# A change to a kernel

A Trainium2 kernel in raw Bass. Each change is traced through the code before it is run; then its result is given, and at the end why.

## The inputs

From the reference program:

~~~python
kernel_name = 'mk_perceiver_d1_seqx_r8_d3f6a2'
~~~

The reference program's inputs, by name, type and shape:

~~~text
x: float32 [1, 128, 512]
ctx_4096: float32 [1, 2048, 512]
mask_BxSxS2_ff0: float32 [1, 128, 2048]
L0_xattn_wq: float32 [512, 4096]
L0_xattn_wk: float32 [512, 1024]
L0_xattn_wv: float32 [512, 1024]
L0_xattn_wo: float32 [4096, 512]
L0_attn_in_proj_w: float32 [18560, 512]
L0_attn_conv_w: float32 [10240, 1, 4]
L0_attn_conv_b: float32 [10240]
L0_attn_dt_bias: float32 [128]
L0_attn_A_log: float32 [128]
L0_attn_D: float32 [128]
L0_attn_norm_weight: float32 [8192]
L0_attn_out_proj_w: float32 [512, 8192]
L0_ffn_weight_quantized: int32 [131072]
L0_ffn_weight_scales: float32 [512, 32]
L0_ffn_weight_zero_points: int32 [512, 32]
L0_ffn_bias: float32 [512]
~~~

## The kernel

This version passes the check below. Parts that the changes do not touch are left out, as marked.

~~~python
from contextlib import ExitStack
import numpy as np
import concourse.bass as bass
from concourse import mybir
F32 = mybir.dt.float32
F32R = mybir.dt.float32r
F16 = mybir.dt.float16
I32 = mybir.dt.int32
ALU = mybir.AluOpType
ACT = mybir.ActivationFunctionType
X_AXIS = mybir.AxisListType.X
P = 128
DM = 512
KC = DM // P
SK = 2048
KB = SK // 512
KT = SK // P
G = 8
HG = 4
# ... lines 20 to 22 left out
HC = 8
PH = 64
NS = 128
MH = 128
TAPS = 4
BCC = 4
XT_TILES = INTER // P + 4 * BCC
NG = 8
QG = 32
PAIRS = (slice(0, KC // 2), slice(KC // 2, KC))
HALF_STEPS = KT // 2
HALVES = (slice(0, DM // 2), slice(DM // 2, DM))
EPS = 1e-5
HALF_SCALE = 2.0 ** 15
# ... lines 37 to 42 stand in the diff
def keep_wait_apart(eng):
    eng.nop(nofuse=True)
def build(nc, x, mask, ctx_t, rope_k_cos, rope_k_sin, rope_q_cos, rope_q_sin, wk, wv, wq, wo, w_dt, w_bc,
          w_hs, w_gate, w_out, conv_w, conv_b, dt_bias, a_log, d_skip, norm_w, q_packed, q_scale, q_zero,
          q_bias, out):
    with ExitStack() as whole:
        def sb(name, shape, dt=F32, scope=whole):
            return scope.enter_context(nc.sbuf_tensor(name, shape, dt))
        xres = sb("xres", [P, DM])
        for_q = ExitStack()
        qx_lo = sb("qx_lo", [P, KC, P], F32R, for_q)
        qx_hi = sb("qx_hi", [P, KC, P], F32R, for_q)
        for_q.close()
        xn = sb("xn", [P, DM])
# ... lines 57 to 99 left out
        wqo_hi = sb("wqo_hi", [P, KC, 512], F32R, attn)
# ... lines 101 to 105 left out
        wqo_raw = sb("wqo_raw", [P, KC, 512], F32, arriving)
# ... lines 107 to 109 left out
        wqo_lo = sb("wqo_lo", [P, KC, 512], F32R, attn)
# ... lines 111 to 124 left out
        attn_hi = sb("attn_hi", [P, HG, P], F32R, output)
        attn_lo = sb("attn_lo", [P, HG, P], F32R, output)
# ... lines 127 to 202 left out
        bank = [whole.enter_context(nc.psum_tensor(f"bank{i}", [P, 512], F32)) for i in range(8)]
        ring_a = bank[0:4]
        ring_b = bank[4:6]
        pv_bank, oq_bank = bank[6], bank[7]
        last_pv_bank = [pv_bank, ring_a[1]]
# ... lines 208 to 211 left out
        head_out_bank = [ring_a[0], ring_a[1], pv_bank, oq_bank]
# ... lines 213 to 227 left out
        names = """consts_ready rounded_ready mask_in bias_in wk_in wv_in
            wq_in wo_in out_stored xres_half_added norm_stats norm_agg norm_eps norm_rstd xn_ready xnT_mm xnT_ready
            qx_hi_ready qx_lo_ready first_wq_hi first_wq_lo wq_hi_ready wq_lo_ready wo_hi_ready wo_lo_ready
            attn_hi_ready attn_lo_ready ctx_hi_ready ctx_lo_ready wk_hi_ready wk_lo_ready wv_hi_ready wv_lo_ready
# ... lines 232 to 251 left out
        def _(sp):
# ... lines 253 to 256 left out
            def load_rope_k(b):
                blk = slice(b * 512, (b + 1) * 512)
                sp.dma_start(cos_k[:, blk], rope_k_cos[:, blk]).then_inc(rope_k_in[b], 16)
                sp.dma_start(sin_k[:, blk], rope_k_sin[:, blk]).then_inc(rope_k_in[b], 16)
            for i, two in enumerate(PAIRS):
                sp.dma_start(ctx_raw[:, 0, two, :], ctx_t[:, two, 0:512]).then_inc(first_ctx_in[i], 16)
            sp.dma_start(wqo_raw[:, :, :], wq[0]).then_inc(s["wq_in"], 16)
# ... lines 264 to 275 left out
            sp.dma_start(wqo_raw[:, :, :], wq[1]).then_inc(s["wq_in"], 16)
# ... lines 277 to 280 left out
            def turn_low(g, h):
                sp.wait_ge(s["low_half_ready"], HG * g + h + 1)
                keep_wait_apart(sp)
                sp.dma_start_transpose(halves[:, h, 1, :].rearrange("p (t q) -> p t q", q=P), halves[:, h, 0, :])\
                    .then_inc(turned_low[h % 2], 16)
            def turn_high(g, h):
                sp.wait_ge(turned_low[h % 2], 32 * g + 16 * (h // 2 + 1))
                keep_wait_apart(sp)
                sp.dma_start_transpose(halves[:, h, 0, :].rearrange("p (t q) -> p t q", q=P), high_half[h])\
                    .then_inc(s["turned_high"], 16)
            def reload_mask(g):
                sp.wait_ge(s["turned_high"], 16 * HG * (g + 1))
                sp.dma_start(mask_sb[:, :], mask).then_inc(s["mask_in"], 16)
# ... lines 294 to 320 stand in the diff
                sp.dma_start(decay[:, slot, :, :].rearrange("p h l -> p (h l)"),
                             decay_rows[c, :].partition_broadcast(P)).then_inc(decay_in[slot], 16)
            sp.wait_ge(s["vproj_ready"], KB * G)
            sp.dma_start(packed[:, :, :], q_packed).then_inc(s["dequant_in"], 16)
            sp.dma_start(scale_sb[:, :, :], q_scale).then_inc(s["dequant_in"], 16)
            sp.dma_start(zero_sb[:, :, :], q_zero).then_inc(s["dequant_in"], 16)
            for i in range(2):
                sp.dma_start(w_gate_sb[:, i, :, :], w_bc[i]).then_inc(gate_in[i], 16)
            sp.dma_start(w_dt_sb[:, :, :], w_dt).then_inc(s["small_in"], 16)
            for dst, src in ((dtb_bc, dt_bias), (alog_bc, a_log), (d_bc, d_skip)):
                sp.dma_start(dst[:, :], src.partition_broadcast(P)).then_inc(s["small_in"], 16)
            sp.dma_start(cw[:, :, :], conv_w).then_inc(s["small_in"], 16)
            sp.dma_start(cb[:, :], conv_b).then_inc(s["small_in"], 16)
# ... lines 334 to 339 left out
            sp.wait_ge(s["scores_ready"], HG * KB * G)
# ... lines 341 to 378 left out
            for i, cols in enumerate(HALVES):
                sp.wait_ge(s["ffn_added"], i + 1)
                sp.dma_start(out[:, cols], xres[:, cols]).then_inc(s["out_stored"], 16)
            sp.wait_ge(s["out_stored"], 32)
        @block.tensor
        def _(pe):
# ... lines 385 to 414 left out
            def project_q(g):
                if first_head(g):
                    pe.wait_ge(s["qx_lo_ready"], 1)
                for c in range(KC):
# ... lines 419 to 422 left out
                    last = pairs(oq_bank[:, :], qx_hi[:, c, :], qx_lo[:, c, :], wqo_hi[:, c, :], wqo_lo[:, c, :],
# ... lines 424 to 433 left out
            def project_qk_and_first_v(g):
# ... lines 435 to 440 left out
                project_v_block(g, 0)
            def project_v_block(g, b):
                if b == 0:
                    pe.wait_ge(s["wv_lo_ready"], g + 1)
                if not first_head(g):
                    pe.wait_ge(s["krope_mul"], KB * g + b + 1)
                elif b == 2:
                    pe.wait_ge(s["krope_mul"], 1)
                elif b == 3:
                    pe.wait_ge(s["v_copied"], 1)
                dst = first_v_bank[b] if first_head(g) else ring_a[b]
                for c in range(KC):
                    last = pairs(dst[:, :], wv_hi[:, c, :], wv_lo[:, c, :],
                                 ctx_hi[:, c, b * 512:(b + 1) * 512], ctx_lo[:, c, b * 512:(b + 1) * 512],
                                 c == 0, c == KC - 1)
                last.then_inc(s["vproj_ready"], 1)
            def transpose_v_block(g, b):
                pe.wait_ge(s["v_copied"], KB * g + b + 1)
                if b == 0:
                    pe.wait_ge(s["qT_lo_ready"], g + 1)
                if b >= 2:
                    pe.wait_ge(s["v_lo_ready"], KB * g + b - 1)
                for t in range(4):
                    dst = ring_b[b % 2][:, t * P:(t + 1) * P]
                    if first_head(g):
                        last = pe.transpose(dst, first_v[b][:, t * P:(t + 1) * P], ident[:, :])
                    else:
                        last = pe.transpose(dst.bitcast(F32R), rope_b_r[:, b % 2, t * P:(t + 1) * P], ident_r[:, :])
                last.then_inc(s["vT_mm"], 1)
# ... lines 470 to 476 left out
                                pe.wait_ge(s["xres_ready"], HG * g + 16 - HG + b + 1)
                            pe.wait_ge(s["k_lo_ready"], KB * g + b + 1)
                            pe.wait_ge(s["v_copied"], KB * g + b + 1)
                        else:
                            pe.wait_ge(s["scores_masked"], HG * KB * g + j - KB + 1)
                        pairs(ring_a[b][:, :], qT_hi[:, h, :], qT_lo[:, h, :], k_hi[:, b * 512:(b + 1) * 512],
                              k_lo[:, b * 512:(b + 1) * 512], True, True).then_inc(s["scores_ready"], 1)
                    if h == 0:
                        transpose_v_block(g, KB - 1)
            def spread_inverse_sums(hi, lo):
                pe.matmul(oq_bank[:, :].rearrange("p (h t) -> p h t", h=HG), ones_r[:, :], hi, start=True, stop=False)
                pe.matmul(oq_bank[:, :].rearrange("p (h t) -> p h t", h=HG), ones_r[:, :], lo, start=False, stop=True)\
                    .then_inc(s["bcast_mm"], 1)
# ... lines 490 to 501 stand in the diff
                    pe.wait_ge(s["probs_ready"], HG * (G - 1) + 2)
                    pe.wait_ge(s["v_lo_ready"], KB * G)
                elif u == HALF_STEPS:
                    pe.wait_ge(s["probs_ready"], HG * G - 1)
                    pe.wait_ge(s["last_exp"], KB)
                if u >= 2:
                    pe.wait_ge(s["pt_lo_ready"], KT * (G - 1) + u - 1)
                for j in range(4):
                    last = pe.transpose(ring_b[(u + 1) % 2][:, j * P:(j + 1) * P].bitcast(F32R),
                                        probs_r[:, 2 * pair + j % 2, (tile + j // 2) * P:(tile + j // 2 + 1) * P],
                                        ident_r[:, :])
                last.then_inc(s["pT_mm"], 1)
            def last_values(u):
                pair, step = u // HALF_STEPS, u % HALF_STEPS
                pe.wait_ge(s["pt_lo_ready"], KT * (G - 1) + u + 1)
                for j in range(2):
                    tile, cols = 2 * step + j, HALVES[j]
                    last = pairs(last_pv_bank[pair][:, 0:DM // 2], v_hi[:, tile, :], v_lo[:, tile, :],
                                 pt_hi[u % 3][:, cols], pt_lo[u % 3][:, cols], tile == 0, tile == KT - 1)
                if step == HALF_STEPS - 1:
# ... lines 522 to 528 stand in the diff
                if pair == 1:
                    last.then_inc(s["half_mm"], 1)
            def attend_last():
                for u in range(KT):
                    if u == 2:
                        pe.wait_ge(s["scores_masked"], HG * KB * G - KB + 1)
                        turn_identity(16, ring_a[0])
                    last_transpose(u)
                    if u == LAST_SPREAD:
                        pe.wait_ge(s["rounded_ready"], 1)
                        pe.wait_ge(s["diag_ready"], 1)
                        spread_inverse_sums(last_diag_hi, last_diag_lo)
                    if u >= 2:
                        last_values(u - 2)
                last_values(KT - 2)
                pe.wait_ge(s["wo_lo_ready"], G)
                last_project_out(0, 0)
                last_values(KT - 1)
                last_project_out(0, 1)
                turn_identity(6, ring_a[2])
                last_project_out(1, 0)
# ... lines 550 to 558 stand in the diff
            pe.wait_ge(s["rounded_ready"], 2)
            transpose_norm(1)
            turn_identity(14, bank[4])
            project_k_block(0, 0)
            project_q(0)
            project_k_block(0, 1)
            project_v_block(0, 0)
            transpose_q(0)
            project_k_block(0, 2)
            project_v_block(0, 1)
            project_v_block(0, 2)
            transpose_v_block(0, 0)
            project_k_block(0, 3)
            transpose_v_block(0, 1)
            project_v_block(0, 3)
            transpose_v_block(0, 2)
            with pe.Fori(0, G - 1) as g:
# ... lines 576 to 583 stand in the diff
            scores(G - 1)
            attend_last()
            transpose_norm(2)
            turn_identity(6, bank[4])
            pe.wait_ge(s["xnT_ready"], 1)
            pe.wait_ge(s["small_in"], 112)
            for c in range(KC):
                last = pe.matmul(dt_bank[:, 0:MH], xnT[:, c, :], w_dt_sb[:, c, :], start=c == 0, stop=c == KC - 1)
            last.then_inc(s["dt_mm"], 1)
            def project_transposed(dst, w, done):
                for t in range(4):
                    for c in range(KC):
                        last = pe.matmul(dst[:, t * P:(t + 1) * P], w[:, c, t * P:(t + 1) * P], xnT[:, c, :],
                                         start=c == 0, stop=c == KC - 1)
# ... lines 598 to 621 left out
            def last_out(i, half):
                n = CH // 2 - 1
                hi, lo = ((y_gT_hi, y_gT_lo), (y_last_hi, y_last_lo))[i]
                dst, cols = (bank[6], bank[0])[half], HALVES[half]
# ... lines 626 to 628 left out
                for t in range(4):
                    pe.wait_ge(s["ygT_lo_ready"], 4 * (2 * n + i) + t + 1)
                    last = pairs(dst[:, 0:DM // 2], hi[:, t, :], lo[:, t, :], w_out_hi[:, i, t, cols],
                                 w_out_lo[:, i, t, cols], i == 0 and t == 0, i == 1 and t == 3)
# ... lines 633 to 712 left out
            for g in range(G):
# ... lines 714 to 734 left out
            transpose_norm(3)
            for dst, cols in zip((bank[5], bank[0]), HALVES):
                for c in range(KC):
                    pe.wait_ge(s["xnT_ready"], 2 + c // 2)
                    pe.wait_ge(s["wT_ready"], c + 1)
                    last = pe.matmul(dst[:, 0:DM // 2], xnT[:, c, :], wT[:, c, cols], start=c == 0, stop=c == KC - 1)
                last.then_inc(s["ffn_mm"], 1)
        @block.scalar
        def _(act):
            def wq_high(g):
                act.wait_ge(s["wq_in"], 16 * (g + 1))
                act.activation(wqo_hi[:, :, :], wqo_raw[:, :, :], ACT.Copy).then_inc(s["wq_hi_ready"], 1)
            def wo_high(g):
                act.wait_ge(s["wo_in"], 16 * (g + 1))
                act.activation(wqo_hi[:, :, :], wqo_raw[:, :, :], ACT.Copy).then_inc(s["wo_hi_ready"], 1)
            def attn_high(g):
                act.wait_ge(s["pv_step"], KT * (g + 1))
                act.activation(attn_hi[:, :, :].rearrange("p h t -> p (h t)"), pv_bank[:, :], ACT.Copy)\
                    .then_inc(s["attn_hi_ready"], 1)
            def q_high(g):
                act.wait_ge(s["qT_mm"], g + 1)
                act.activation(qT_hi[:, :, :].rearrange("p h t -> p (h t)"), ring_b[0][:, :], ACT.Copy)\
                    .then_inc(s["qT_hi_ready"], 1)
            def k_high(g, b):
                act.wait_ge(s["krope_add"], KB * g + b + 1)
                act.activation(k_hi[:, b * 512:(b + 1) * 512], rope_a[:, (b + 1) % 2, :], ACT.Copy)\
                    .then_inc(s["k_hi_ready"], 1)
            def q_and_k_high(g):
                k_high(g, 0)
                q_high(g)
                k_high(g, 1)
                wo_high(g - 1)
                k_high(g, 2)
                k_high(g, 3)
            def exps_and_halves(g):
                for h in range(HG):
                    act.wait_ge(s["neg_max_ready"], HG * g + h + 1)
                    act.activation(probs[:, h, :], probs[:, h, :], ACT.Exp, bias=neg_max[:, h:h + 1],
                                   accum_out=row_sum[:, h:h + 1]).then_inc(s["probs_ready"], 1)
                    act.wait_ge(s["probs_ready"], HG * g + h + 1)
                    if h == 2:
                        act.wait_ge(s["scores_masked"], HG * KB * (g + 1))
                    act.activation(high_half[h], probs[:, h, :], ACT.Copy, scale=HALF_SCALE)\
                        .then_inc(s["high_half_ready"], 1)
            def turned_high_parts(g):
                for t in range(KT):
                    if t == 0:
                        act.wait_ge(s["turned_high"], 16 * HG * (g + 1))
                    if t == 2:
                        act.wait_ge(s["k_lo_ready"], KB * (g + 2))
                    if t >= 3:
# ... lines 786 to 791 stand in the diff
                            .then_inc(s["inverse_ready"], 1)
                v_copy(g + 1, 1)
            def v_copy(g, b):
                act.wait_ge(s["vproj_ready"], KB * g + max(b, 2 * (b % 2)) + 1)
                act.wait_ge(s["krope_add"], KB * g + KB)
                if b == 1:
                    act.wait_ge(s["pv_step"], KT * g - 1)
                if b >= 2:
                    act.wait_ge(s["vT_mm"], KB * g + b - 1)
                act.activation(rope_b[:, b % 2, :], ring_a[b][:, :], ACT.Copy).then_inc(s["v_copied"], 1)
            def v_high(g, b):
                act.wait_ge(s["vT_mm"], KB * g + b + 1)
                act.activation(v_hi[:, 4 * b:4 * b + 4, :].rearrange("p t d -> p (t d)"), ring_b[b % 2][:, :],
                               ACT.Copy).then_inc(s["v_hi_ready"], 1)
            def v_rest(g):
# ... lines 807 to 813 stand in the diff
                h, blk = HG - 1, slice(b * 512, (b + 1) * 512)
                act.activation(probs[:, h, blk], probs[:, h, blk], ACT.Exp, bias=neg_max[:, h:h + 1],
                               accum_out=block_max[:, h, b:b + 1]).then_inc(s["last_exp"], 1)
            def last_exps():
                for h in range(HG - 1):
                    act.wait_ge(s["neg_max_ready"], HG * (G - 1) + h + 1)
                    act.activation(probs[:, h, :], probs[:, h, :], ACT.Exp, bias=neg_max[:, h:h + 1],
                                   accum_out=row_sum[:, h:h + 1]).then_inc(s["probs_ready"], 1)
            def last_attn_high(pair):
                act.wait_ge(s["attn_out_ready"], pair + 1)
                act.activation(attn_hi[:, 2 * pair:2 * pair + 2, :].rearrange("p h t -> p (h t)"),
                               probs[:, 1, 256 * pair:256 * (pair + 1)], ACT.Copy).then_inc(s["attn_hi_ready"], 1)
            def last_pt_high():
                for u in range(KT):
                    if u == 2:
                        act.wait_ge(s["k_lo_ready"], KB * G)
                    if u % 2 == 1 and u // 2 < KB:
                        if u == 1:
                            act.wait_ge(s["neg_max_ready"], HG * G)
                        last_exp_block(u // 2)
                    act.wait_ge(s["pT_mm"], u + 1)
                    act.activation(pt_hi[u % 3], ring_b[(u + 1) % 2][:, :], ACT.Copy).then_inc(s["pt_hi_ready"], 1)
                    if u == LAST_SPREAD:
                        act.wait_ge(s["bcast_mm"], 1)
                        act.activation(probs[:, 2, 0:512], oq_bank[:, :], ACT.Copy).then_inc(s["bcast_ready"], 1)
                    if u == KT - 2:
                        last_attn_high(0)
            def ctx_high(b, pieces=slice(0, KC)):
                act.activation(ctx_hi[:, pieces, b * 512:(b + 1) * 512], ctx_raw[:, b, pieces, :], ACT.Copy)\
# ... lines 843 to 846 left out
            act.activation(qx_hi[:, :, :].rearrange("p c t -> p (c t)"), oq_bank[:, :], ACT.Copy)\
# ... lines 848 to 851 left out
            for two, done in zip(PAIRS, (s["first_wq_hi"], s["wq_hi_ready"])):
                act.activation(wqo_hi[:, two, :], wqo_raw[:, two, :], ACT.Copy).then_inc(done, 1)
# ... lines 854 to 856 left out
            def first_v_copy(b):
                act.wait_ge(s["vproj_ready"], b + 1)
                act.wait_ge(s["ctx_lo_ready"], 2 * b + 2)
                act.activation(first_v[b], first_v_bank[b][:, :], ACT.Copy).then_inc(s["v_copied"], 1)
# ... lines 861 to 871 left out
            v_high(0, 0)
            k_high(0, 2)
            v_high(0, 1)
# ... lines 875 to 877 left out
            act.activation(rope_b[:, 1, :], first_v_bank[KB - 1][:, :], ACT.Copy).then_inc(s["v_copied"], 1)
            v_high(0, 2)
            with act.Fori(0, G - 1) as g:
                v_high(g, KB - 1)
# ... lines 882 to 887 left out
            v_high(G - 1, KB - 1)
# ... lines 889 to 892 left out
            act.activation(xnT[:, :, :].rearrange("p c t -> p (c t)"), oq_bank[:, :], ACT.Copy)\
                .then_inc(s["xnT_ready"], 1)
            act.wait_ge(s["xnT_ready"], 1)
            act.activation(xnT_hi[:, :, :], xnT[:, :, :], ACT.Copy).then_inc(s["xnT_hi_ready"], 1)
            act.wait_ge(s["small_in"], 112)
            act.activation(alog_bc[:, :], alog_bc[:, :], ACT.Exp).then_inc(s["neg_a"], 1)
            act.activation(same_step_bank[:, :].rearrange("p (h l) -> p h l", h=4),
                           ident[:, :].unsqueeze(1).broadcast_to([P, 4, P]), ACT.Copy).then_inc(s["same_step_ready"], 1)
# ... lines 901 to 904 left out
            for i in range(BCC):
# ... lines 906 to 914 left out
                if i == 2:
                    act.wait_ge(gate_in[0], 32)
                    act.activation(w_gate_hi[:, :, :], w_gate_sb[:, 0, :, :], ACT.Copy)\
# ... lines 918 to 923 left out
            def gate_high(n, i):
                act.wait_ge(gate_in[i], 16 * n + 32)
                act.activation(w_gate_hi[:, :, :], w_gate_sb[:, i, :, :], ACT.Copy).then_inc(s["gate_hi_ready"], 1)
            def out_high(n, i):
# ... lines 928 to 932 left out
                act.activation(w_out_hi[:, i, :, :], w_out_sb[:, i, :, :], ACT.Copy).then_inc(s["wout_hi_ready"], 1)
# ... lines 934 to 990 left out
            act.activation(squares[:, :], hs_bank(0, 1)[:, :], ACT.Copy).then_inc(s["second_hs_copied"], 1)
# ... lines 992 to 1000 left out
            def wT_copy(c):
                act.wait_ge(s["wT_mm"], c + 1)
                act.activation(wT[:, c, :], bank[1 + c][:, :], ACT.Copy).then_inc(s["wT_ready"], 1)
            for c in range(KC - 1):
                wT_copy(c)
            for half, cols in enumerate(HALVES):
                act.wait_ge(s["xnT_mm"], 3 + half)
                act.activation(xnT[:, PAIRS[half], :].rearrange("p c t -> p (c t)"),
                               (oq_bank, bank[6])[half][:, cols], ACT.Copy).then_inc(s["xnT_ready"], 1)
            wT_copy(KC - 1)
        @block.vector
        def _(dve):
            def half_stats(n, half):
                if n > 1:
                    dve.wait_ge(s["xres_half_added"], 2 * (n - 2) + half + 1)
                dve.bn_stats(stats[:, half, :], xres[:, HALVES[half]]).then_inc(s["norm_stats"], 1)
            def layer_norm(n, meanwhile=None):
# ... lines 1018 to 1022 left out
                dve.tensor_scalar(xn[:, :], xres[:, :], mean_var[:, 0:1], rstd[:, 0:1], ALU.subtract, ALU.mult)\
                    .then_inc(s["xn_ready"], 1)
            def k_rotate(g, b):
                blk, slot = slice(b * 512, (b + 1) * 512), (b + 1) % 2
# ... lines 1027 to 1041 left out
            def q_rotate(g):
                dve.wait_ge(s["qproj_ready"], g + 1)
                q = oq_bank[:, :].rearrange("p (h two d) -> p h two d", h=HG, two=2)
                qb = rope_b[:, 0, :].rearrange("p (h two d) -> p h two d", h=HG, two=2)
# ... lines 1046 to 1052 left out
                dve.tensor_tensor(rope_a[:, 0, :], rope_a[:, 0, :], rope_b[:, 0, :], ALU.add)\
                    .then_inc(s["qrope_add"], 1)
            def q_low(g):
                dve.wait_ge(s["qT_hi_ready"], g + 1)
                dve.tensor_tensor(qT_lo[:, :, :].rearrange("p h t -> p (h t)"), ring_b[0][:, :],
                                  qT_hi[:, :, :].rearrange("p h t -> p (h t)").bitcast(F32), ALU.subtract)\
                    .then_inc(s["qT_lo_ready"], 1)
            def low_half(g, h):
                dve.wait_ge(s["high_half_ready"], HG * g + h + 1)
                dve.scalar_tensor_tensor(halves[:, h, 0, :], probs[:, h, :], HALF_SCALE, high_half[h], ALU.mult,
                                         ALU.subtract).then_inc(s["low_half_ready"], 1)
            def q_and_k(g):
                low_half(g - 1, 0)
                low_half(g - 1, 1)
# ... lines 1067 to 1074 stand in the diff
            def v_low(g, b):
                dve.wait_ge(s["v_hi_ready"], KB * g + b + 1)
                dve.tensor_tensor(v_lo[:, 4 * b:4 * b + 4, :].rearrange("p t d -> p (t d)"), ring_b[b % 2][:, :],
                                  v_hi[:, 4 * b:4 * b + 4, :].rearrange("p t d -> p (t d)").bitcast(F32),
                                  ALU.subtract).then_inc(s["v_lo_ready"], 1)
            def row_max(g, h):
                dve.wait_ge(s["scores_masked"], HG * KB * g + KB * (h + 1))
                dve.tensor_reduce(neg_max[:, h:h + 1], block_max[:, h, :], X_AXIS, ALU.max, negate=True)\
                    .then_inc(s["neg_max_ready"], 1)
            def mask_scores(g):
                for h in range(HG):
                    for b in range(KB):
                        dve.wait_ge(s["mask_in"], 16 * (g + 1))
                        dve.wait_ge(s["scores_ready"], HG * KB * g + KB * h + b + 1)
# ... lines 1089 to 1095 left out
                    if h == 0:
                        v_low(g, KB - 1)
                row_max(g, HG - 1)
            first_three, fourth = slice(0, HG - 1), slice(HG - 1, HG)
# ... lines 1100 to 1102 left out
            def last_split_inverse(heads, count):
# ... lines 1104 to 1106 left out
                dve.tensor_tensor(inv_lo[:, heads], inv_sum[:, heads], inv_hi[:, heads].bitcast(F32), ALU.subtract)\
# ... lines 1108 to 1112 left out
            def last_sums_step(t):
                if t == 2:
                    dve.wait_ge(s["probs_ready"], HG * G - 1)
                    last_invert(first_three, G)
# ... lines 1117 to 1123 left out
                if t == 8:
                    dve.wait_ge(s["last_exp"], KB)
                    dve.tensor_reduce(row_sum[:, fourth], block_max[:, HG - 1, :], X_AXIS, ALU.add)\
                        .then_inc(s["last_sum_ready"], 1)
                    dve.wait_ge(s["last_sum_ready"], 1)
                    last_invert(fourth, G + 1)
                if t == 9:
                    last_split_inverse(fourth, 2)
                if t == 10:
                    last_diagonal(last_diag_hi, fourth, inv_sum)
                    dve.wait_ge(s["inv_lo_ready"], 2)
                    last_diagonal(last_diag_lo, fourth, inv_lo).then_inc(s["diag_ready"], 1)
            def last_scale_out(pair):
                two = slice(256 * pair, 256 * (pair + 1))
                dve.wait_ge(s["bcast_ready"], 1)
                dve.wait_ge(s["pv_ready"], 1 + pair)
                dve.tensor_tensor(probs[:, 1, two], last_pv_bank[pair][:, 0:DM // 2], probs[:, 2, two], ALU.mult)\
                    .then_inc(s["attn_out_ready"], 1)
            def last_attn_low(pair):
                two = slice(2 * pair, 2 * pair + 2)
                dve.wait_ge(s["attn_hi_ready"], G + pair)
                dve.tensor_tensor(attn_lo[:, two, :].rearrange("p h t -> p (h t)"),
                                  probs[:, 1, 256 * pair:256 * (pair + 1)],
                                  attn_hi[:, two, :].rearrange("p h t -> p (h t)").bitcast(F32), ALU.subtract)\
                    .then_inc(s["attn_lo_ready"], 1)
            def inverse_sums(g):
                dve.wait_ge(s["probs_ready"], HG * (g + 1))
                if not (isinstance(g, int) and g == 0):
                    dve.wait_ge(s["qT_mm"], g + 2)
                dve.reciprocal(inv_sum, row_sum[:, :]).then_inc(s["inv_sum_ready"], 1)
            def turned_low_parts(g):
                for t in range(KT):
                    if t == 0:
                        for low in turned_low:
                            dve.wait_ge(low, 32 * (g + 1))
                        dve.wait_ge(s["turned_high"], 16 * HG * (g + 1))
                    if t >= 3:
                        dve.wait_ge(s["pv_step"], KT * g + t - 2)
                    dve.tensor_copy(pt_lo[t % 3].rearrange("p (h q) -> p h q", h=HG), halves[:, :, 1, t * P:(t + 1) * P])\
# ... lines 1163 to 1168 stand in the diff
                    dve.tensor_tensor(pt_lo[t % 3], ring_b[(t + 1) % 2][:, :], pt_hi[t % 3].bitcast(F32), ALU.subtract)\
                        .then_inc(s["pt_lo_ready"], 1)
                    last_sums_step(t)
                    if t == KT - 3:
                        last_scale_out(0)
                    if t == KT - 2:
                        last_attn_low(0)
            def add_head(g, h):
                dve.wait_ge(s["oproj_ready"], HG * g + h + 1)
                dve.wait_ge(s["xres_ready"], 16 + HG * g + h)
# ... lines 1179 to 1188 stand in the diff
            layer_norm(1)
            def ctx_low(b, i, pieces=slice(0, KC)):
                dve.wait_ge(s["ctx_hi_ready"], i)
                dve.tensor_tensor(ctx_lo[:, pieces, b * 512:(b + 1) * 512], ctx_raw[:, b, pieces, :],
                                  ctx_hi[:, pieces, b * 512:(b + 1) * 512].bitcast(F32), ALU.subtract)\
                    .then_inc(s["ctx_lo_ready"], 1)
            def first_k_rotate(b):
                dve.wait_ge(rope_k_in[b], 64 if b == 0 else 32)
                k_rotate(0, b)
            ctx_low(0, 1, PAIRS[0])
            dve.wait_ge(s["qx_hi_ready"], 1)
            dve.tensor_tensor(qx_lo[:, :, :].rearrange("p c t -> p (c t)"), oq_bank[:, :],
                              qx_hi[:, :, :].rearrange("p c t -> p (c t)").bitcast(F32), ALU.subtract)\
                .then_inc(s["qx_lo_ready"], 1)
            ctx_low(0, 2, PAIRS[1])
            for two, high, low in zip(PAIRS, ("first_wq_hi", "wq_hi_ready"), ("first_wq_lo", "wq_lo_ready")):
                dve.wait_ge(s[high], 1)
                dve.tensor_tensor(wqo_lo[:, two, :], wqo_raw[:, two, :], wqo_hi[:, two, :].bitcast(F32), ALU.subtract)\
# ... lines 1207 to 1210 left out
            q_rotate(0)
            ctx_low(2, 5, PAIRS[0])
            ctx_low(2, 6, PAIRS[1])
            first_k_rotate(0)
            q_low(0)
            first_k_rotate(1)
            ctx_low(3, 7)
            first_k_rotate(2)
            v_low(0, 0)
            first_k_rotate(3)
            v_low(0, 1)
            v_low(0, 2)
            with dve.Fori(0, G - 1) as g:
                mask_scores(g)
# ... lines 1225 to 1233 stand in the diff
                v_low(g + 1, 2)
            def low_digits():
                dve.wait_ge(s["dequant_in"], 48)
                dve.tensor_scalar(digits[:, :, :, 0], packed[:, :, :], 15, None, ALU.bitwise_and)\
                    .then_inc(s["digits_ready"], 1)
            def high_digits():
                dve.tensor_scalar(digits[:, :, :, 1], packed[:, :, :], 4, None, ALU.arith_shift_right)\
                    .then_inc(s["digits_ready"], 1)
            def subtract_zeros(rows):
                dve.wait_ge(s["digits_ready"], 2)
                for o in rows:
                    dve.tensor_tensor(levels[:, o, :].rearrange("p (g k) -> p g k", g=QG),
                                      digits[:, o, :, :].rearrange("p (g k) two -> p g (k two)", g=QG),
                                      zero_sb[:, o, :].unsqueeze(2).broadcast_to([P, QG, DM // QG]), ALU.subtract)\
                        .then_inc(s["digits_off"], 1)
            mask_scores(G - 1)
# ... lines 1250 to 1252 left out
            for half, src in enumerate((oq_bank, bank[0])):
                cols = HALVES[half]
                dve.wait_ge(s["half_mm"], half + 1)
                dve.tensor_tensor(xres[:, cols], xres[:, cols], src[:, 0:DM // 2], ALU.add)\
# ... lines 1257 to 1268 left out
            dve.tensor_tensor(xnT_lo[:, :, :], xnT[:, :, :], xnT_hi[:, :, :].bitcast(F32), ALU.subtract)\
# ... lines 1270 to 1323 left out
            def ygT_low(n, i, last_chunk=False):
                c = 2 * n + i
                for t in range(4):
# ... lines 1327 to 1329 left out
                    dve.scalar_tensor_tensor(lo[:, t, :], ygT_bank(t, c)[:, t * P:(t + 1) * P],
                                             nw[:, bass.ds(4 * c + t, 1)], hi[:, t, :].bitcast(F32),
                                             ALU.mult, ALU.subtract).then_inc(s["ygT_lo_ready"], 1)
# ... lines 1333 to 1414 left out
            for half, src in enumerate((bank[6], bank[0])):
                cols = HALVES[half]
                dve.wait_ge(s["half_mm"], half + 3)
                dve.scalar_tensor_tensor(xres[:, cols], src[:, 0:DM // 2], group_scale[:, 0:1], xres[:, cols],
# ... lines 1419 to 1423 left out
            dve.tensor_scalar(xn[:, :], xres[:, :], mean_var[:, 0:1], None, ALU.subtract).then_inc(s["xn_ready"], 1)
# ... lines 1425 to 1429 left out
            for half, src in enumerate((bank[5], bank[0])):
                cols = HALVES[half]
                dve.wait_ge(s["ffn_mm"], half + 1)
                dve.scalar_tensor_tensor(xres[:, cols], src[:, 0:DM // 2], rstd[:, 0:1], xres[:, cols], ALU.mult,
                                         ALU.add).then_inc(s["ffn_added"], 1)
        @block.gpsimd
        def _(pool):
            def norm_scale(n):
                pool.wait_ge(s["norm_agg"], n)
                pool.tensor_scalar(var_eps[:, :], mean_var[:, 1:2], EPS, None, ALU.add).then_inc(s["norm_eps"], 1)
                pool.wait_ge(s["norm_eps"], n)
                pool.tensor_tensor(rstd[:, :], var_eps[:, :], half_neg[:, :], ALU.pow).then_inc(s["norm_rstd"], 1)
            def split_weight(raw, hi, lo, arrived, hi_done, lo_done, g):
                pool.wait_ge(arrived, 16 * (g + 1))
                keep_wait_apart(pool)
                pool.tensor_copy(hi[:, :, :], raw[:, :, :]).then_inc(hi_done, 1)
# ... lines 1446 to 1453 stand in the diff
                                       ALU.subtract)\
                        .then_inc(s["k_lo_ready"], 1)
            def split_wk(g):
                split_weight(wk_raw, wk_hi, wk_lo, s["wk_in"], s["wk_hi_ready"], s["wk_lo_ready"], g)
            def split_wv(g):
                split_weight(wv_raw, wv_hi, wv_lo, s["wv_in"], s["wv_hi_ready"], s["wv_lo_ready"], g)
            def wqo_low(hi_ready, done, g):
# ... lines 1461 to 1466 stand in the diff
            pool.tensor_copy(ones_r[:, :], ones[:, :]).then_inc(s["rounded_ready"], 1)
            pool.affine_select(out=ident[:, :], in_=ones[:, :], compare_op=ALU.is_equal, fill=0.0, base=0,
                               pattern=[[-1, P]], channel_multiplier=1).then_inc(s["consts_ready"], 1)
            pool.wait_ge(s["consts_ready"], 3)
            pool.tensor_copy(ident_r[:, :], ident[:, :]).then_inc(s["rounded_ready"], 1)
            norm_scale(1)
            split_wk(0)
            split_wv(0)
            k_low(0)
            with pool.Fori(1, G) as g:
# ... lines 1477 to 1484 stand in the diff
                pool.wait_ge(s["wout_hi_ready"], 2 * n + i + 1)
                pool.tensor_tensor(w_out_lo[:, i, :, :], w_out_sb[:, i, :, :], w_out_hi[:, i, :, :].bitcast(F32),
                                   ALU.subtract).then_inc(s["wout_lo_ready"], 1)
            def gate_low(n, i):
                pool.wait_ge(s["gate_hi_ready"], 2 * n + i + 1)
                pool.tensor_tensor(w_gate_lo[:, i, :, :], w_gate_sb[:, i, :, :], w_gate_hi[:, :, :].bitcast(F32),
                                   ALU.subtract).then_inc(s["gate_lo_ready"], 1)
            def last_gate_low():
                pool.wait_ge(s["gate_hi_ready"], CH)
                for two in PAIRS:
                    pool.tensor_tensor(w_gate_lo[:, 1, two, :], w_gate_sb[:, 1, two, :],
                                       w_gate_hi[:, two, :].bitcast(F32), ALU.subtract).then_inc(s["last_gate_lo"], 1)
            def group_norm(n):
# ... lines 1498 to 1509 left out
            pool.tensor_tensor(w_gate_lo[:, 0, :, :], w_gate_sb[:, 0, :, :], w_gate_hi[:, :, :].bitcast(F32),
                               ALU.subtract).then_inc(s["first_gate_lo"], 1)
# ... lines 1512 to 1554 left out
def kernel(**inputs):
# ... lines 1556 to 1561 left out
    gate_end, hs_end, bc_end = INTER, 2 * INTER, 2 * INTER + 2 * G * NS
    k_cos, k_sin, q_cos, q_sin = _rope_tables()
    laid = {
# ... lines 1565 to 1571 left out
        "wo": a["L0_xattn_wo"].reshape(G, HG, DH, DM).transpose(0, 2, 1, 3),
# ... lines 1573 to 1597 left out
~~~

## The check

Each version is built for the chip and then run in the instruction-level simulator with its race detector on. The run must end, and the outputs must be finite and agree with the reference within bounds. A version can fail by a data race, a semaphore race, a deadlock, NaN or inf, wrong values, a read of memory that it has not written, or a refusal by the build. The simulator fills memory that was never written with NaN and refuses most reads of bytes that still belong to an earlier tile. The race detector takes semaphore waits and drains, with what follows from them, as order. Queue order serves between TensorE's matmuls and transposes, except in the row-tile case below; on another engine it does not order a compute instruction's write after an earlier compute instruction's read, whatever the distance. It also counts as data races, when nothing orders them, two engines on one PSUM bank and 32-partition quadrant, reads included; two matmuls from different row tiles of one tiling mode into one bank and quadrant; and two Pool instructions in which different Q7 cores both read or both write the same 16 partitions, the cores being counted from each operand's start partition. A wait on an engine's compute instruction covers its earlier compute instructions. Most reads of SBUF or PSUM bytes last written under another tensor's name are refused, padding included.

## Change 1, to the kernel above

~~~diff
--- before.py
+++ after.py
@@ -37,6 +37,7 @@
 LOWEST = -3.4028234663852886e38
 SUM_STEPS = (1, 3)
 LAST_SPREAD = 12
+VALUE_TURN = 6
 def at_least(eng, sem, count):
     if not isinstance(count, int) or count > 0:
         eng.wait_ge(sem, count)
@@ -294,27 +295,28 @@
             def turn_first_heads(g):
                 turn_low(g, 0)
                 turn_low(g, 1)
+                turn_high(g, 0)
+                turn_high(g, 1)
                 sp.wait_ge(s["qproj_ready"], g + 2)
                 sp.dma_start(wqo_raw[:, :, :], wo[g]).then_inc(s["wo_in"], 16)
-                turn_high(g, 0)
-                turn_high(g, 1)
+            def turn_last_heads(g):
                 turn_low(g, 2)
+                turn_low(g, 3)
                 turn_high(g, 2)
-            def turn_last_head(g):
-                turn_low(g, 3)
                 turn_high(g, 3)
-                reload_mask(g)
             with sp.Fori(2, G) as g:
                 turn_first_heads(g - 2)
+                turn_last_heads(g - 2)
                 sp.wait_ge(s["kproj_ready"], KB * g)
                 sp.dma_start(wk_raw[:, :, :], wk[g]).then_inc(s["wk_in"], 16)
-                turn_last_head(g - 2)
+                reload_mask(g - 2)
                 sp.wait_ge(s["vproj_ready"], KB * g)
                 sp.dma_start(wv_raw[:, :, :], wv[g]).then_inc(s["wv_in"], 16)
                 sp.wait_ge(s["oproj_ready"], HG * (g - 1))
                 sp.dma_start(wqo_raw[:, :, :], wq[g]).then_inc(s["wq_in"], 16)
             turn_first_heads(G - 2)
-            turn_last_head(G - 2)
+            turn_last_heads(G - 2)
+            reload_mask(G - 2)
             sp.wait_ge(s["oproj_ready"], HG * (G - 1))
             sp.dma_start(wqo_raw[:, :, :], wo[G - 1]).then_inc(s["wo_in"], 16)
             def load_decay(c, slot):
@@ -490,12 +492,15 @@
             def attend(g):
                 project_v_block(g + 1, 1)
                 project_v_block(g + 1, 2)
+                project_v_block(g + 1, 3)
                 pe.wait_ge(s["v_lo_ready"], KB * (g + 1))
                 for t in range(KT):
                     pe.wait_ge(s["pt_hi_ready"], KT * g + t + 1)
                     pe.wait_ge(s["pt_lo_ready"], KT * g + t + 1)
                     pairs(pv_bank[:, :], v_hi[:, t, :], v_lo[:, t, :], pt_hi[t % 3], pt_lo[t % 3], t == 0, t == KT - 1)\
                         .then_inc(s["pv_step"], 1)
+                    if t == VALUE_TURN:
+                        transpose_v_block(g + 1, 0)
             def last_transpose(u):
                 pair, tile = u // HALF_STEPS, 2 * (u % HALF_STEPS)
                 if u == 0:
@@ -522,7 +527,7 @@
                     last.then_inc(s["pv_ready"], 1)
             def last_project_out(pair, half):
                 dst, cols = (oq_bank, bank[0])[half], HALVES[half]
-                pe.wait_ge(s["attn_lo_ready"], G + pair)
+                pe.wait_ge(s["attn_lo_ready"], 2 * (G - 1) + pair + 1)
                 for h in (2 * pair, 2 * pair + 1):
                     last = pairs(dst[:, 0:DM // 2], attn_hi[:, h, :], attn_lo[:, h, :], wqo_hi[:, h, cols],
                                  wqo_lo[:, h, cols], h == 0, h == HG - 1)
@@ -550,9 +555,9 @@
                 last_project_out(1, 1)
             def project_out(g):
                 pe.wait_ge(s["wo_lo_ready"], g + 1)
-                pe.wait_ge(s["attn_lo_ready"], g + 1)
                 pe.wait_ge(s["inverse_ready"], g + 1)
                 for h in range(HG):
+                    pe.wait_ge(s["attn_lo_ready"], 2 * g + h // 2 + 1)
                     pairs(head_out_bank[h][:, :], attn_hi[:, h, :], attn_lo[:, h, :], wqo_hi[:, h, :],
                           wqo_lo[:, h, :], True, True).then_inc(s["oproj_ready"], 1)
             pe.wait_ge(s["consts_ready"], 3)
@@ -576,8 +581,6 @@
                 scores(g)
                 project_qk_and_first_v(g + 1)
                 attend(g)
-                transpose_v_block(g + 1, 0)
-                project_v_block(g + 1, 3)
                 transpose_v_block(g + 1, 1)
                 project_out(g)
                 transpose_v_block(g + 1, 2)
@@ -786,6 +789,8 @@
                         act.wait_ge(s["pv_step"], KT * g + t - 2)
                     act.activation(pt_hi[t % 3].rearrange("p (h q) -> p h q", h=HG), halves[:, :, 0, t * P:(t + 1) * P],
                                    ACT.Copy).then_inc(s["pt_hi_ready"], 1)
+                    if t == VALUE_TURN + 2:
+                        v_high(g + 1, 0)
                     if t == SUM_STEPS[1]:
                         act.wait_ge(s["inv_sum_ready"], g + 1)
                         act.activation(inverse[:, :], inv_sum, ACT.Copy, scale=1.0 / HALF_SCALE)\
@@ -807,7 +812,8 @@
                 for b in range(KB - 1):
                     if b == 0:
                         attn_high(g - 1)
-                    v_high(g, b)
+                    else:
+                        v_high(g, b)
                     if b + 2 < KB:
                         v_copy(g, b + 2)
             def last_exp_block(b):
@@ -1067,8 +1073,8 @@
                 k_rotate(g, 0)
                 q_rotate(g)
                 low_half(g - 1, 2)
+                low_half(g - 1, 3)
                 k_rotate(g, 1)
-                low_half(g - 1, 3)
                 k_rotate(g, 2)
                 q_low(g)
                 k_rotate(g, 3)
@@ -1163,6 +1169,8 @@
                         .then_inc(s["pt_lo_ready"], 1)
                     if t == SUM_STEPS[0]:
                         inverse_sums(g)
+                    if t == VALUE_TURN + 4:
+                        v_low(g + 1, 0)
             def last_pt_low():
                 for t in range(KT):
                     dve.wait_ge(s["pt_hi_ready"], KT * (G - 1) + t + 1)
@@ -1179,10 +1187,12 @@
                 dve.scalar_tensor_tensor(xres[:, :], head_out_bank[h][:, :], inverse[:, h:h + 1], xres[:, :], ALU.mult,
                                          ALU.add).then_inc(s["xres_ready"], 1)
             def attn_low(g):
-                dve.wait_ge(s["attn_hi_ready"], g + 1)
-                dve.tensor_tensor(attn_lo[:, :, :].rearrange("p h t -> p (h t)"), pv_bank[:, :],
-                                  attn_hi[:, :, :].rearrange("p h t -> p (h t)").bitcast(F32), ALU.subtract)\
-                    .then_inc(s["attn_lo_ready"], 1)
+                for pair, cols in enumerate(HALVES):
+                    two = slice(2 * pair, 2 * pair + 2)
+                    dve.wait_ge(s["attn_hi_ready"], g + 1)
+                    dve.tensor_tensor(attn_lo[:, two, :].rearrange("p h t -> p (h t)"), pv_bank[:, cols],
+                                      attn_hi[:, two, :].rearrange("p h t -> p (h t)").bitcast(F32), ALU.subtract)\
+                        .then_inc(s["attn_lo_ready"], 1)
             dve.wait_ge(s["xres_ready"], 16)
             half_stats(1, 0)
             half_stats(1, 1)
@@ -1225,9 +1235,8 @@
                 q_and_k(g + 1)
                 turned_low_parts(g)
                 attn_low(g)
-                v_low(g + 1, 0)
+                v_low(g + 1, 1)
                 add_head(g, 0)
-                v_low(g + 1, 1)
                 add_head(g, 1)
                 add_head(g, 2)
                 add_head(g, 3)
@@ -1446,8 +1455,8 @@
                 pool.wait_ge(hi_done, g + 1)
                 pool.tensor_tensor(lo[:, :, :], raw[:, :, :], hi[:, :, :].bitcast(F32), ALU.subtract)\
                     .then_inc(lo_done, 1)
-            def k_low(g):
-                for b in range(KB):
+            def k_low(g, blocks=range(KB)):
+                for b in blocks:
                     blk = slice(b * 512, (b + 1) * 512)
                     pool.wait_ge(s["k_hi_ready"], KB * g + b + 1)
                     pool.tensor_tensor(k_lo[:, blk], rope_a[:, (b + 1) % 2, :], k_hi[:, blk].bitcast(F32),
@@ -1461,6 +1470,14 @@
                 pool.wait_ge(hi_ready, g + 1)
                 pool.tensor_tensor(wqo_lo[:, :, :], wqo_raw[:, :, :], wqo_hi[:, :, :].bitcast(F32), ALU.subtract)\
                     .then_inc(done, 1)
+            def wo_low_quarters(g, quarters):
+                for h in quarters:
+                    if h == 0:
+                        pool.wait_ge(s["wo_hi_ready"], g + 1)
+                    last = pool.tensor_tensor(wqo_lo[:, h, :], wqo_raw[:, h, :], wqo_hi[:, h, :].bitcast(F32),
+                                              ALU.subtract)
+                    if h == HG - 1:
+                        last.then_inc(s["wo_lo_ready"], 1)
             pool.memset(half_neg[:, :], -0.5).then_inc(s["consts_ready"], 1)
             pool.memset(ones[:, :], 1.0).then_inc(s["consts_ready"], 1)
             pool.wait_ge(s["consts_ready"], 2)
@@ -1477,8 +1494,10 @@
                 split_wk(g)
                 wqo_low(s["wq_hi_ready"], s["wq_lo_ready"], g)
                 split_wv(g)
-                k_low(g)
-                wqo_low(s["wo_hi_ready"], s["wo_lo_ready"], g - 1)
+                k_low(g, range(2))
+                wo_low_quarters(g - 1, range(2))
+                k_low(g, range(2, KB))
+                wo_low_quarters(g - 1, range(2, HG))
             split_weight(wqo_raw, wqo_hi, wqo_lo, s["wo_in"], s["wo_hi_ready"], s["wo_lo_ready"], G - 1)
             norm_scale(2)
             def out_low(n, i):
~~~

### Trace

1. Hunks in diff order.
 - New constant VALUE_TURN = 6.
 - SP: `turn_high` of heads 0 and 1 goes before the wo load; lows 2 and 3 go before highs 2 and 3; the wk load comes after all turns, then the mask reload. Touches halves, wqo_raw, wk_raw, mask_sb, turned_low, turned_high.
 - PE `attend`: V block 3 projected up front into ring_a[3]; V block 0 transposed into ring_b[0] after step 6.
 - PE `last_project_out` and `project_out`: new attn_lo_ready counts. The PE loop drops the two moved calls.
 - ACT: `v_high(g + 1, 0)` at t = 8; `v_rest` skips v_high for b = 0.
 - DVE: `low_half(g - 1, 3)` goes before `k_rotate(g, 1)`; `v_low(g + 1, 0)` at t = 10; `attn_low` becomes two halves; `v_low(g + 1, 1)` goes before add_head 0.
 - Pool: k_low takes a range of blocks; wo_low is split into quarters and interleaved with it.

2. SP turns: can two transposes share a count ambiguously? turned_low[0] takes heads 0 and 2, turned_low[1] heads 1 and 3. For g = 0, `turn_high(0)` waits for 16 and `turn_high(1)` for 16, both before `turn_low(2)` is issued, so only one DMA at a time is in flight on each semaphore. Heads 2 and 3 then use different semaphores and wait for 32 each. For g = 3 the values are 112 and 128. Every printed waiter on turned_high asks for the full 16*HG*(g+1), so the in-flight increments cannot satisfy it early. All transposes come from SP, one descriptor stream, so the Trainium skill's warning about two transposing streams does not bite. turn_high(h) overwrites halves[:, h, 0, :] only after the low turn of h, which read it.

3. Does SP block for ever with the wo load placed later? `turn_high(1)` needs low_half 1, which needs only ACT's exp and high half. `qproj_ready >= g + 2` then comes from PE. The wo load feeds wo_high on ACT, which sits after k_high(1). DVE reaches k_rotate(1) after low_half 3, and low_half 3 needs only `exps_and_halves` of the older group, fed by row maxima that mask_scores has already produced. So nothing ahead of wo_high waits on wo. ACT's loop lines 882 to 887 are left out, but high_half_ready for head 3 carries no dependency on K work in the printed function.

4. wk load and mask reload: the wk load waits for kproj_ready KB*g, which PE reaches in project_qk_and_first_v without the next mask. The reload waits for all four high turns, so whichever of the high halves lives in mask_sb has been read. In the tail, G - 2 runs turns, reload and the wo load in the same order. Closed.

5. V block 3 early: who last used ring_a[3]? K block 3, read by k_rotate(g+1, 3). `project_v_block` waits for krope_mul at KB*(g+1)+4, all four blocks. Can DVE reach that while PE waits? It needs K and Q projections and transpose_q, which precede attend, plus Pool's k_lo of early blocks. Pool's order is k_low 0, 1, two wo quarters, k_low 2, 3; the quarters wait for wo_high, which depends on q projection only. No wait returns to PE's blocked point. Nothing printed then writes ring_a[3] until scores, which waits for v_copied KB*g+4; head_out_bank holds ring_a[0], ring_a[1], pv_bank and oq_bank.

6. V transpose after step 6: is its source present? It waits for v_copied KB*(g+1)+1. The increment for block 1 comes at the end of turned_high_parts; `v_rest` copies only blocks 2 and 3. For the increments to have the old meanings, block 0 must be copied earlier, so within lines left out ahead of turned_high_parts. rope_b[:, 0] therefore held V block 0 throughout the attend loop already. Its overwriter, v_copy(g+1, 2), waits for vT_mm KB*(g+1)+1.

7. Destination ring_b[0]: last read by q_low, covered by qT_lo_ready g+2; the older V block 2 there is covered by v_lo_ready KB*(g+1) at the head of attend. The open accumulation lies in pv_bank, a different bank, so by the Trainium skill's PSUM page the transpose clears none of its has_written bits.

8. v_high at t = 8: does it overwrite V tiles still in use? It writes v_hi tiles 0 to 3, which group g reads in steps 0 to 3. vT_mm is incremented after step 6 in PE order, and PE writes and reads finish in order, so those reads are over. Steps 7 to 15 read tiles 7 to 15. DVE's earlier reads of those v_hi tiles precede v_lo_ready, which PE waited for.

9. Deadlock around t = 8? ACT issues pt_hi for t = 8 before blocking on vT_mm. PE needs pt through t = 6 and v_copied. ACT reaches t = 8 after pv_step 6. DVE issues pt_lo 6 independently, and at t = 10 issues pt_lo 10 before waiting for v_hi_ready KB*(g+1)+1. ACT's later t values need pv_step, which PE supplies from parts already issued. For the last trip, g = G - 2, block 0 of group G - 1 follows the same path. The cycle does not close.

10. v_low at t = 10 writes v_lo tiles 0 to 3, ordered after PE's reads through v_high and vT_mm. ring_b[0] is read by ACT then DVE, ordered by v_hi_ready; PE rewrites it only in block 2, waiting for v_lo_ready KB*(g+1)+1. Counts stay in block order: v_hi_ready 1 at t = 8, 2 and 3 in v_rest, 4 at the next trip; v_lo_ready likewise.

11. After the loop: v_rest goes attn_high, v_copy 2 (needs vT_mm 1, present), v_high 1 (needs vT_mm 2), v_copy 3, v_high 2. PE transposes block 1 straight after attend, using v_copied 2, and DVE's v_low 1 comes before add_head 0. Transpose 1 precedes project_out, so v_low 1 does not wait for an add. Block 2 follows project_out and needs v_lo_ready 1 and v_copied 3. No cycle.

12. attn_lo halves: each writes two heads, 256 columns, from `pv_bank[:, cols]`; shapes agree. Group 0 gives counts 1 and 2; heads 0, 1 wait for 1 and heads 2, 3 for 2. Could head 2 hit pv_bank during a read? head_out_bank[2] is pv_bank, but its matmul waits for the second half, the last DVE read, and attn_hi_ready covers ACT's read. Heads 0 and 1 write ring_a[0] and ring_a[1], already copied (v_copied 2 was awaited). After G - 1 = 7 groups the count is 14; last_attn_low makes 15 and 16, and `2 * (G - 1) + pair + 1` asks 15 and 16. No other waiter is printed.

13. Pool quarters: h runs 0, 1 then 2, 3; wo_hi_ready is awaited at h = 0, and the increment sits on h = 3. A wait on that increment covers the earlier quarters. wqo_lo's old reader, q projection, finished before wo_in. All operands are SBUF, 128 partitions, so the core mapping is the same. ACT's t = 2 wait for k_lo_ready KB*(g+2) depends on quarters 0 and 1 only, whose wo_high is earlier on ACT. k_low(0) keeps all four blocks.

14. Weighing: no ordering fault or cycle was found. The riskiest new access is the overwrite of v_hi and v_lo block 0 during attend, closed by `act.wait_ge(s["vT_mm"], KB * g + b + 1)` on a transpose issued after step 6. Left-out ACT loop lines and aliases remain a small doubt. The forecast is that the version passes.

Verdict before the run: it passes the check (chance of passing: 88 in 100).

### Result

The version passed the check. It also gave the right result on a Trainium2 chip.

## Why change 1 passed

A near version failed with a data race:

~~~text
PsumBankConflict: PSUM bank conflict (core 0): DVE READ(bank6) and the earlier Activation READ(bank6) both use PSUM bank 6, partitions 0-31, and nothing orders them: the earlier instruction is Activation instruction #60 and engine DVE is only synchronized with Activation instructions through #59.
Prior Instruction I-2107 : ACT Activation out=[dt.float32r@attn_hi_set+256:[[512, 128], [1, 256]]] in=[dt.float32@bank6_set+256:[[512, 128], [1, 256]], 0, 1, 0] func=ActivationFunctionType.Copy  update:S[attn_hi_ready]++1
[cut]
~~~

From that version to this one:

~~~diff
--- before.py
+++ after.py
@@ -753,7 +753,6 @@
             def attn_high(g):
                 act.wait_ge(s["pv_step"], KT * (g + 1))
-                for pair, cols in enumerate(HALVES):
-                    act.activation(attn_hi[:, 2 * pair:2 * pair + 2, :].rearrange("p h t -> p (h t)"),
-                                   pv_bank[:, cols], ACT.Copy).then_inc(s["attn_hi_ready"], 1)
+                act.activation(attn_hi[:, :, :].rearrange("p h t -> p (h t)"), pv_bank[:, :], ACT.Copy)\
+                    .then_inc(s["attn_hi_ready"], 1)
             def q_high(g):
                 act.wait_ge(s["qT_mm"], g + 1)
@@ -1149,5 +1148,5 @@
             def last_attn_low(pair):
                 two = slice(2 * pair, 2 * pair + 2)
-                dve.wait_ge(s["attn_hi_ready"], 2 * (G - 1) + pair + 1)
+                dve.wait_ge(s["attn_hi_ready"], G + pair)
                 dve.tensor_tensor(attn_lo[:, two, :].rearrange("p h t -> p (h t)"),
                                   probs[:, 1, 256 * pair:256 * (pair + 1)],
@@ -1191,5 +1190,5 @@
                 for pair, cols in enumerate(HALVES):
                     two = slice(2 * pair, 2 * pair + 2)
-                    dve.wait_ge(s["attn_hi_ready"], 2 * g + pair + 1)
+                    dve.wait_ge(s["attn_hi_ready"], g + 1)
                     dve.tensor_tensor(attn_lo[:, two, :].rearrange("p h t -> p (h t)"), pv_bank[:, cols],
                                       attn_hi[:, two, :].rearrange("p h t -> p (h t)").bitcast(F32), ALU.subtract)\
~~~

The easiest place to break is the split `attn_low`. It reads `pv_bank` in two halves, and ACT's `attn_high` reads the same bank. Here `attn_high` is one ACT read of all 512 columns with one increment. Both halves of `attn_low` wait for `dve.wait_ge(s["attn_hi_ready"], g + 1)`, so every DVE read of the bank follows the whole ACT read.

The near version read the bank on ACT in two halves with an increment each, and DVE waited for `2 * g + pair + 1`. At pair 0 that count is met by ACT's first half, while the second half may still be reading. The message gives I-2107, the ACT read at `bank6_set+256`, as instruction #60, with DVE synchronized only through #59. DVE's partner is not named with an id; it is likely the pair 0 subtraction. Different columns are no protection. The rule, in the check and on the Trainium skill's PSUM page, is one bank and 32-partition quadrant, reads included.

The counts fit the single increment: seven groups give 7, `last_attn_high` raises it to 8 and 9, and `last_attn_low` waits for `G + pair`, which is 8 and 9. PE's side fits too: `attn_lo_ready` reaches 14, then 15 and 16.

The trace in hindsight. The forecast was right. Step 12 decided the nearest risk: it checked the halves and noted that attn_hi_ready covers ACT's read, but used it only for head 2's matmul. It did not ask whether DVE's first half could meet ACT still reading the bank.

Step 5 is false: "depends on q projection only". The wo load now also follows `turn_high(g, 0)` and `turn_high(g, 1)`, as step 3 had traced, and wo_high follows k_high of block 1.

Step 6 rested on left-out lines for block 0's copy, and step 4 on where the high halves live. The result settles for this run the doubt that step 14 left about left-out ACT lines and aliases.

To carry over. When a PSUM bank's read is split into pieces on one engine, check that its wait covers the other engine's last read of that bank and quadrant, because disjoint columns still collide.
